# A change to a kernel

A Trainium2 kernel in raw Bass. Each change is traced through the code before it is run; then its result is given, and at the end why.

## The inputs

The reference program's inputs, by name, type and shape:

~~~text
x: float32 [8, 1024, 128]
adj: float32 [8, 1024, 1024]
nodemask: float32 [8, 1024]
L0_gnn_W: float32 [128, 128]
L0_gnn_a: float32 [4, 64]
L1_gnn_W: float32 [128, 128]
L1_gnn_b: float32 [128]
L1_gnn_a1: float32 [128]
L1_gnn_a2: float32 [128]
L1_gnn_att_b: float32 []
L2_gnn_W1: float32 [5, 128, 256]
L2_gnn_b1: float32 [5, 256]
L2_gnn_W2: float32 [5, 256, 128]
L2_gnn_b2: float32 [5, 128]
L2_gnn_fusion_w: float32 [5]
L3_gnn_W_q: float32 [128, 128]
L3_gnn_W_k: float32 [128, 128]
L3_gnn_W_v: float32 [128, 128]
L3_gnn_W_e: float32 [8, 1]
L3_gnn_W_o: float32 [128, 128]
~~~

## The kernel

This version passes the check below. Parts that the changes do not touch are left out, as marked.

~~~python
from contextlib import ExitStack
import concourse.bass as bass
import numpy as np
from concourse import mybir
ALU = mybir.AluOpType
ACT = mybir.ActivationFunctionType
F32 = mybir.dt.float32
BF16 = mybir.dt.bfloat16
AX_X = mybir.AxisListType.X
RMAX = bass.bass_isa.ReduceOp.max
P = 128
B, N, D = 8, 1024, 128
NT = N // P
# ... lines 14 to 18 left out
G, GN, DH = 5, 25, 256
GROUPS = [list(range(25)), [0, 1, 2, 3, 4, 5, 6, 7, 8], [0, 9, 10, 11, 12, 13, 14],
# ... lines 21 to 23 left out
EPS = 1e-5
# ... lines 25 to 44 stand in the diff
    return ({key: 5 + n % 3 for n, key in enumerate(keys)},
            {key: keys[n - 3] if n >= 3 else None for n, key in enumerate(keys)})
BANK, BEFORE = bank_plan()
def build(nc, a):
    with ExitStack() as ctx:
# ... lines 50 to 73 left out
        maskall = sb("maskall", [P, B * NT])
# ... lines 75 to 78 left out
        xr = sb("xr", [P, NT, D])
        yr = sb("yr", [P, NT, D])
# ... lines 81 to 84 left out
        v0_all = sb("v0", [P, NT * H0 * (D0 + 1) + C0 - D0 - 1])
        v0 = v0_all[:, 0:NT * H0 * (D0 + 1)].rearrange("p (t h c) -> p t h c", t=NT, h=H0)
# ... lines 87 to 89 left out
        tB = sb("tB", [P, NT, H0])
        tE = sb("tE", [P, NT, H0])
        tmx = sb("tmx", [P, H0])
        tall = sb("tall", [P, H0])
# ... lines 94 to 108 left out
        h25 = oT[:, 0, 0:G * 2 * GN].rearrange("p (g n) -> p g n", g=G * 2)
        f25 = sb("f25", [GN, D])
        flata = ringa[:].rearrange("p a n -> p (a n)")
        sup1 = flata[0:GN, 0:G * DH]
        sup2 = flata[0:GN, 2 * N:2 * N + G * D]
        o25 = flata[0:GN, 3 * N:3 * N + G * D].rearrange("p (g d) -> p g d", g=G)
        adjb = sb("adjb", [P, 2, HALF])
        neg = sb("neg", [P, 2, N], BF16)
        negT = sb("negT", [P, NT, N], BF16)
        x3 = sb("x3", [P, NT, D])
        qk_all = sb("qk", [P, 2, H3 * N], BF16)
        qk = qk_all[0:KQ + 1].rearrange("p s (h n) -> p s h n", h=H3)
        qs, ks = qk[:, 0], qk[:, 1]
        ring = sb("ring", [P, SLOTS, N])
        flat = ring[:].rearrange("p a n -> p (a n)")
        parts = flat[:, 0:3 * N].bitcast(BF16).rearrange("p (s c n) -> p s c n", s=2, c=3)
        rest = ring[:, 3:5]
# ... lines 126 to 132 left out
        x3T, o3n = oz[:, 0], oz[:, 1].rearrange("p (t d) -> p t d", t=NT)
# ... lines 134 to 139 left out
        mrow = ring[0:B * NT, 6, 0:P]
# ... lines 141 to 161 left out
        mask_ok = signal("mask_ok")
# ... lines 163 to 167 left out
        nadjT_ok = signal("nadjT_ok")
# ... lines 169 to 201 left out
        s1_ok = signal("s1_ok")
# ... lines 203 to 205 left out
        negT_ok = signal("negT_ok", head=1)
# ... lines 207 to 218 left out
        neg_ok = signal("neg_ok", 2 * NT, head=2)
# ... lines 220 to 235 left out
        shift_in = signal("shift_in", 16)
# ... lines 237 to 239 left out
        oT3_ok = signal("oT3_ok", 2)
# ... lines 241 to 253 left out
        def at(eng, b, s, k):
            if isinstance(b, int):
                return PER[s] * b + k + HEAD[s]
            value = registers[eng]
            eng.reg_mul(value, b[0], PER[s])
            eng.reg_add(value, value, PER[s] * b[1] + k + HEAD[s])
            return value
# ... lines 261 to 276 left out
        def turns(eng, early, late):
# ... lines 278 to 287 stand in the diff
        def _(sp):
            def load(dst, src, **how):
                sp.dma_start(dst, src, **how).then_inc(weights_in, 16)
            for n, name in enumerate(names):
                load(raw[:, n, :], a[name])
            load(ident[:], a["ident"])
            load(gpair[:], a["gpair"])
            load(grow[:], a["grow"])
            sp.wait_ge(setup_g, 1)
            for h in range(H0):
                for half in range(2):
                    load(ablk[D0 * h:D0 * h + D0, H0 * half + h:H0 * half + h + 1],
                         a["L0_gnn_a"][h, D0 * half:D0 * half + D0].rearrange("(d o) -> d o", o=1))
            for n, name in enumerate(["L1_gnn_a1", "L1_gnn_a2", "L1_gnn_b"]):
                load(acol[:, n:n + 1], a[name].rearrange("(d o) -> d o", o=1))
            load(b1x[:, 0:D], a["L1_gnn_b"].rearrange("(o d) -> o d", o=1))
            load(attb, a["L1_gnn_att_b"].rearrange("(o d) -> o d", o=1))
            load(w2a[:].rearrange("p (g e) -> p g e", g=G), a["L2_gnn_W1"].rearrange("g d e -> d g e"))
            load(b2a[:], a["L2_gnn_b1"].rearrange("g (c e) -> e (g c)", e=P), allow_slow_non_contiguous=True)
            load(w2b[:].rearrange("p (g c) d -> p g c d", g=G), a["L2_gnn_W2"].rearrange("g (c e) d -> e g c d", e=P))
            load(b2b[:], a["L2_gnn_b2"].rearrange("(o g) d -> o (g d)", o=1))
            load(fus, a["L2_gnn_fusion_w"].rearrange("(o g) -> o g", o=1).broadcast_to([GN, G]))
            load(web[:], a["L3_gnn_W_e"].rearrange("h o -> o h").broadcast_to([P, H3]))
            load(mrow, a["nodemask"].rearrange("b (t p) -> (b t) p", p=P))
# ... lines 312 to 338 stand in the diff
                    sp.wait_ge(part3_ok, at(sp, b, part3_ok, side + 1))
                    sp.dma_start(parts_d[side].rearrange("c p n -> p c n"), parts[:, side]).then_inc(parts_out, 16)
                sp.wait_ge(parts_out, at(sp, b, parts_out, 32))
                for g in range(2):
                    heads = slice(4 * g, 4 * g + 4)
                    for side in range(2):
                        for t, pair in enumerate(TERMS):
# ... lines 346 to 368 stand in the diff
        @block.gpsimd
        def _(pool):
# ... lines 371 to 376 left out
            pool.wait_ge(setup_g, 6)
# ... lines 378 to 383 stand in the diff
                pool.wait_ge(agr_ok, at(pool, b, agr_ok, 1))
                pool.tensor_tensor(agr[:], a25[:].unsqueeze(1).broadcast_to([GN, G, GN]), gpair[:], ALU.mult)\
# ... lines 386 to 406 stand in the diff
                        pool.wait_ge(y0_ok, at(pool, b, y0_ok, 1))
                    pool.tensor_tensor(
                        eh.rearrange("p t (h d) -> p t h d", h=2),
# ... lines 410 to 418 stand in the diff
                        pool.wait_ge(adjb_in[half], at(pool, b, adjb_in[half], 16 * (t + 1)))
# ... lines 420 to 441 stand in the diff
            act.wait_ge(setup_v, 5)
# ... lines 443 to 446 left out
            def early(b):
                def root(layer):
                    act.wait_ge(ln_aggr, at(act, b, ln_aggr, NT * (layer + 1)))
# ... lines 450 to 560 stand in the diff
            steps = [0]
# ... lines 562 to 575 left out
            step(nc.vector.tensor_copy(maskall[:], banks(2, 1)[:, 0:B * NT]))
# ... lines 577 to 591 left out
                                                op0=ALU.mult, op1=ALU.mult))
# ... lines 593 to 633 stand in the diff
                                dve.wait_ge(c_ok, at(dve, b, c_ok, h + 1))
                            if m >= 2 and q == 0:
                                dve.wait_ge(pv0, at(dve, b, pv0, m - 1))
# ... lines 637 to 643 stand in the diff
                    dve.wait_ge(o0_ps, at(dve, b, o0_ps, g + 1))
# ... lines 645 to 647 left out
                    nc.vector.scalar_tensor_tensor(out=den[:, :, mine], in0=emp[:, :, mine], scalar=float(N),
# ... lines 649 to 654 stand in the diff
                    dve.wait_ge(den0_ok, at(dve, b, den0_ok, 2 * g + 2))
# ... lines 656 to 668 stand in the diff
                        "p (t n) -> p t n", t=k)[:, :, D]).then_inc(s2_ok, 1)
                dve.wait_ge(agr_ok, at(dve, b, agr_ok, 2))
                nc.vector.reduce_sum(deg[:, 0], agr[:], AX_X).then_inc(deg_ok, 1)
                dve.wait_ge(deg_ok, at(dve, b, deg_ok, 1))
# ... lines 673 to 679 stand in the diff
                dve.wait_ge(dinv_ok, at(dve, b, dinv_ok, 2))
# ... lines 681 to 684 left out
# ... lines 685 to 698 stand in the diff
# ... lines 699 to 709 left out
                for o, t in sums:
# ... lines 711 to 730 stand in the diff
                                            ALU.max, ALU.mult).then_inc(o25_ok, 1)
                dve.wait_ge(o25_ok, at(dve, b, o25_ok, G))
# ... lines 733 to 745 stand in the diff
                    dve.wait_ge(mx_ok, at(dve, b, mx_ok, max(k - 1, 0)))
                    dve.wait_ge(mxs_ps, at(dve, b, mxs_ps, k + 1)).then_inc(waits_alone, 1)
                    nc.vector.tensor_tensor_reduce(
# ... lines 749 to 768 stand in the diff
                dve.wait_ge(sh_ok, at(dve, b, sh_ok, 1))
# ... lines 770 to 778 stand in the diff
# ... lines 779 to 781 left out
# ... lines 782 to 804 stand in the diff
# ... lines 805 to 808 left out
            tr(banks(2, 1)[:, 0:B * NT], mrow, ident[0:B * NT, 0:B * NT]).then_inc(setup_t, 1)
# ... lines 810 to 819 left out
# ... lines 820 to 825 stand in the diff
                        if u >= 3:
                            pe.wait_ge(adjT_ok, at(pe, b, adjT_ok, u - 2))
                        for j in range(4):
# ... lines 829 to 852 stand in the diff
                        elif g == 1:
                            pe.wait_ge(y0_ok, at(pe, b, y0_ok, 1))
                        for half in range(2):
# ... lines 856 to 865 stand in the diff
                            for q in range(2):
                                first = (H0 * t + 2 * g + q) * (D0 + 1)
                                last = mm(banks(half, 1)[C0 * q:C0 * (q + 1)], v0_all[:, first:first + C0],
# ... lines 869 to 881 stand in the diff
                for _, bank, t, k in threes():
                    for i in range(k):
                        out = bank[:, i * (D + 1):(i + 1) * (D + 1)]
# ... lines 885 to 891 stand in the diff
# ... lines 892 to 894 left out
# ... lines 895 to 941 stand in the diff
                        reader = {"max": mx_ok, "score": p3_ok, "shift": shT_ok}[what]
# ... lines 943 to 948 left out
                def scores(k):
                    g, t, q, half = unit(k)
                    out, cols = free(("score", k)), slice(half * HALF, (half + 1) * HALF)
                    mm(out, identb[:], negT[:, t, cols], start=True, stop=False)
                    mm(out, ks[:, 4 * g + q, t * P:(t + 1) * P], qs[:, 4 * g + q, cols], start=False, stop=True)\
# ... lines 954 to 959 stand in the diff
# ... lines 960 to 963 left out
# ... lines 964 to 1024 stand in the diff
        'L3_gnn_W_k', 'L3_gnn_W_v', 'L3_gnn_W_e', 'L3_gnn_W_o']
def shape_constants():
    pair = np.zeros((GN, G, GN), np.float32)
    row = np.zeros((GN, G), np.float32)
    for g, nodes in enumerate(GROUPS):
        row[nodes, g] = 1.0
        pair[np.ix_(nodes, [g], nodes)] = 1.0
    return {"ident": np.eye(P, dtype=np.float32), "gpair": pair, "grow": row}
def kernel(**inputs):
# ... lines 1034 to 1044 left out
    aps["out"] = nc.dram_tensor("out_nodes", (B, N, D), F32, kind="ExternalOutput").ap()
    build(nc, aps)
    return _run(nc, [arrays], core_ids=[0]).results[0]["out_nodes"]
~~~

## The check

Each version is built for the chip and then run in the instruction-level simulator with its race detector on. The run must end, and the outputs must be finite and agree with the reference within bounds. A version can fail by a data race, a semaphore race, a deadlock, NaN or inf, wrong values, a read of memory that it has not written, or a refusal by the build. The simulator fills memory that was never written with NaN and refuses most reads of bytes that still belong to an earlier tile.

## Change 1, to the kernel above

~~~diff
--- before.py
+++ after.py
@@ -25,20 +25,23 @@
 TERMS = [(0, 0), (0, 1), (1, 0), (1, 1), (0, 2), (2, 0)]
 KQ = D3 * len(TERMS)
 SLOTS = 7
-A_STAGES = ([("adj", t) for t in range(NT)] + ["h0", "tB"]
-            + [s for g in range(2) for s in [("c", g)] + [("p0", g, t) for t in range(NT)] + [("o", g)]]
-            + ["ln0", "h1", "s1", "att1", "ln1", "sup1", "h25", "sup2", "o25", "ln2"])
-B_STAGES = (["x3", "qk", "parts", "stack"] + [("max", t) for t in range(NT)]
-            + ["shift"] + [s for g in range(2) for s in [("att", g, t) for t in range(NT)] + [("end", g)]]
-            + ["on", "z", "ln3"])
+A_STAGES = (["load"] + [("adj", t) for t in range(NT)] + ["h0", "h0x", "tall", "tB", "v0"]
+            + [s for g in range(2) for s in [("c", g, 0), ("c", g, 1)] + [("p0", g, t) for t in range(NT)]
+               + [("o", g), ("y0", g)]]
+            + ["mean0", "ln0", "h1", "s1"] + [("att1", t) for t in range(NT)] + ["y1", "mean1", "ln1", "x25", "sup1", "h25",
+               "sup2", "o25", "f25", "mean2", "ln2", "negT"])
+B_STAGES = (["x3", "x3T", "qk", "rest", "parts", "stack"] + [("max", t, c) for t in range(NT) for c in range(4)]
+            + ["shift", "shift row"]
+            + [s for g in range(2) for s in [("att", g, t, c) for t in range(NT) for c in range(2)] + [("end", g)]]
+            + ["o3", "on", "z", "mean3", "ln3"])
 def merged():
     order, a = [], 0
     for n in range(len(B_STAGES)):
-        order.append("B")
-        while a < (len(A_STAGES) - 1) * (n + 1) // len(B_STAGES):
-            order.append("A")
+        order.append(("B", B_STAGES[n]))
+        while a < (len(A_STAGES) - 2) * (n + 1) // len(B_STAGES):
+            order.append(("A", A_STAGES[a]))
             a += 1
-    return order + ["A"]
+    return order + [("A", s) for s in A_STAGES[a:]]
 ORDER = merged()
 def bank_plan():
     keys = [("max", k) for k in range(16 * NT)] + [("shift", 0)] + [("score", k) for k in range(16 * NT)]
@@ -278,10 +281,12 @@
             for _ in early(0):
                 pass
             with eng.Fori(0, B - 1) as r:
-                stages = {"A": early((r, 1)), "B": late((r, 0))}
-                left = {"A": list(A_STAGES), "B": list(B_STAGES)}
-                for which in ORDER:
-                    assert next(stages[which]) == left[which].pop(0)
+                work = {"A": early((r, 1)), "B": late((r, 0))}
+                coming = {which: next(work[which]) for which in work}
+                for which, stage in ORDER:
+                    if coming[which] == stage:
+                        coming[which] = next(work[which], None)
+                assert coming == {"A": None, "B": None}
             for _ in late(B - 1):
                 pass
         @block.sync
@@ -312,27 +317,27 @@
             for s in (adjT_ps, agr_ok, ln_ok, negT_ok, neg_ok, mx_ok, sc_ps, y3_ok, stored, *stack_in):
                 sp.wait_ge(setup_v, SETUP_V).then_inc(s, HEAD[s])
             def early(b):
+                yield "load"
                 sp.wait_ge(ln_ok, at(sp, b, ln_ok, 0))
                 sp.dma_start(xr[:], of(x_d, b)).then_inc(x_in, 16)
                 for t in range(NT):
+                    yield "adj", t
                     sp.wait_ge(adjT_ps, at(sp, b, adjT_ps, 2 * t - 2))
                     sp.wait_ge(agr_ok, at(sp, b, agr_ok, 1 if t >= 2 else 0))
                     sp.dma_start(adja[:, t % 2], of(a["adj"], b)[t * P:(t + 1) * P]).then_inc(adja_in[t % 2], 16)
-                    yield "adj", t
-                for s in A_STAGES[NT:]:
-                    yield s
             def late(b):
+                yield "x3"
                 def load_adj(t):
                     for half in range(2):
                         sp.wait_ge(neg_ok, at(sp, b, neg_ok, 2 * t + half - 1))
                         sp.dma_start(adjb[:, half], of(a["adj"], b)[t * P:(t + 1) * P, half * HALF:(half + 1) * HALF])\
                             .then_inc(adjb_in[half], 16)
                 load_adj(0)
-                yield "x3"
+                yield "qk"
                 load_adj(1)
-                yield "qk"
+                yield "parts"
                 load_adj(2)
-                yield "parts"
+                yield "stack"
                 for g in range(2):
                     sp.wait_ge(stack_in[g], at(sp, b, stack_in[g], 0))
                 for side in range(2):
@@ -346,23 +351,16 @@
                             sp.dma_start(qk[D3 * t:D3 * t + D3, side, heads, :],
                                          parts_d[side, pair[side]].rearrange("(h d) n -> d h n", h=H3)[:, heads])\
                                 .then_inc(stack_in[g], 16)
-                yield "stack"
-                for t in range(NT):
+                for t in range(NT):
+                    yield "max", t, 0
                     if t + 3 < NT:
                         load_adj(t + 3)
-                    yield "max", t
+                yield "shift row"
                 sp.wait_ge(shT_ok, at(sp, b, shT_ok, 1))
                 sp.dma_start(qs[KQ:KQ + 1].rearrange("o h (t n) -> o (h t) n", n=P), shT[:]).then_inc(shift_in, 16)
-                yield "shift"
-                for g in range(2):
-                    for t in range(NT):
-                        yield "att", g, t
-                    yield "end", g
-                yield "on"
-                yield "z"
+                yield "ln3"
                 sp.wait_ge(ln3_ok, at(sp, b, ln3_ok, NT))
                 sp.dma_start(of(out_d, b), o3n).then_inc(stored, 16)
-                yield "ln3"
             turns(sp, early, late)
             sp.wait_ge(stored, at(sp, B, stored, 0))
         W_ALL = 16 * (len(names) + 3 + 2 * H0 + 3 + 1 + 1 + 4 + 2 + 1)
@@ -378,6 +376,7 @@
             pool.memset(v3[:, :, :, D3:D3 + 1], 1.0).then_inc(setup_g, 1)
             pool.wait_ge(setup_v, SETUP_V)
             def early(b):
+                yield "adj", 0
                 pool.wait_ge(adja_in[0], at(pool, b, adja_in[0], 16))
                 pool.wait_ge(ln_ok, at(pool, b, ln_ok, 0))
                 pool.tensor_tensor(a25[:], adja[0:GN, 0, 0:GN], ident[0:GN, 0:GN], ALU.add).then_inc(agr_ok, 1)
@@ -386,21 +385,17 @@
                     .then_inc(agr_ok, 1)
                 first = b * NT if isinstance(b, int) else (b[0] + b[1]) * NT
                 pool.tensor_copy(msk[:], maskall[:, bass.ds(first, NT)]).then_inc(mask_ok, 1)
-                for t in range(NT):
-                    yield "adj", t
-                yield "h0"
+                yield "tall"
                 pool.wait_ge(tmax_ok, at(pool, b, tmax_ok, 1)).then_inc(waits_alone, 1)
                 pool.partition_all_reduce(tall[:], tmx[:], P, RMAX).then_inc(tall_ok, 1)
+                yield "v0"
                 pool.wait_ge(tBE_ok, at(pool, b, tBE_ok, 2))
                 pool.wait_ge(h0_ok, at(pool, b, h0_ok, 3))
                 pool.tensor_tensor(v0[:, :, :, 0:D0], hx[:, :, 0:D].rearrange("p t (h d) -> p t h d", h=H0),
                                    tB[:].unsqueeze(3).broadcast_to([P, NT, H0, D0]), ALU.mult).then_inc(v0_ok, 1)
                 pool.tensor_copy(v0[:, :, :, D0:D0 + 1], tB[:].unsqueeze(3)).then_inc(v0_ok, 1)
-                yield "tB"
                 for g in range(2):
-                    yield "c", g
-                    for t in range(NT):
-                        yield "p0", g, t
+                    yield "y0", g
                     pool.wait_ge(emp_ok, at(pool, b, emp_ok, g + 1))
                     pool.wait_ge(hsum_ok, at(pool, b, hsum_ok, 1))
                     if g == 1:
@@ -410,9 +405,6 @@
                         emp[:, :, 2 * g:2 * g + 2].unsqueeze(3).broadcast_to([P, NT, 2, D0]),
                         hsum[:, C0 * g:C0 * g + C0].rearrange("p (h d) -> p h d", h=2).unsqueeze(1)
                         .broadcast_to([P, NT, 2, D0]), ALU.mult).then_inc(eh_ok, 1)
-                    yield "o", g
-                for s in A_STAGES[A_STAGES.index("ln0"):]:
-                    yield s
             def late(b):
                 def mask(t):
                     for half in range(2):
@@ -420,22 +412,19 @@
                         pool.wait_ge(mx_ok, at(pool, b, mx_ok, 2 * H3 * max(t - 1, 0))).then_inc(waits_alone, 1)
                         pool.tensor_scalar(neg[:, t % 2, half * HALF:(half + 1) * HALF], adjb[:, half], -1.0, BIG,
                                            ALU.add, ALU.mult).then_inc(neg_ok, 1)
+                yield "x3"
                 mask(0)
-                yield "x3"
+                yield "qk"
                 mask(1)
-                yield "qk"
+                yield "parts"
                 for side in range(2):
                     pool.wait_ge(part2_ok, at(pool, b, part2_ok, side + 1))
                     pool.tensor_tensor(parts[:, side, 2], rest[:, side], parts[:, side, 1], ALU.subtract)\
                         .then_inc(part3_ok, 1)
-                yield "parts"
-                yield "stack"
-                for t in range(NT):
+                for t in range(NT):
+                    yield "max", t, 3
                     if t + 2 < NT:
                         mask(t + 2)
-                    yield "max", t
-                for s in B_STAGES[B_STAGES.index("shift"):]:
-                    yield s
             turns(pool, early, late)
         @block.scalar
         def _(act):
@@ -450,111 +439,108 @@
                     nc.scalar.activation(sd[:], mv[:, :, 1], ACT.Sqrt, bias=epst[:, 0:1]).then_inc(ln_root, 1)
                 act.wait_ge(negT_ok, at(act, b, negT_ok, 0))
                 for t in range(NT):
+                    yield "adj", t
                     for part in range(2):
                         u = 2 * t + part
                         act.wait_ge(adjT_ps, at(act, b, adjT_ps, u + 1))
                         copy(adjT[:, 4 * part:4 * part + 4, t * P:(t + 1) * P],
                              banks(u % 3, 1).rearrange("p (j n) -> p j n", j=4), adjT_ok)
-                    yield "adj", t
+                yield "h0"
                 act.wait_ge(xT_ps, at(act, b, xT_ps, 1))
                 copy(xT[:], banks(0, 2), xT_ok)
+                yield "h0x"
                 act.wait_ge(t_ok, at(act, b, t_ok, 3))
                 for _, bank, t, k in threes():
                     copy(hx[:, t:t + k, 0:D],
                          bank[:, 0:k * (D + H0)].rearrange("p (t n) -> p t n", t=k)[:, :, 0:D], h0_ok)
-                yield "h0"
+                yield "v0"
                 act.wait_ge(hsum_ps, at(act, b, hsum_ps, 1))
                 copy(hsum[:], banks(2, 1)[:, 0:D], hsum_ok)
                 act.wait_ge(td_ok, at(act, b, td_ok, 1))
                 nc.scalar.activation(tB[:], tt[:], ACT.Exp, scale=0.2).then_inc(tBE_ok, 1)
                 nc.scalar.activation(tE[:], tt[:], ACT.Exp, scale=0.8).then_inc(tBE_ok, 1)
-                yield "tB"
                 for g in range(2):
                     for q in range(2):
+                        yield "c", g, q
                         act.wait_ge(c_relu, at(act, b, c_relu, 2 * g + q + 1))
                         nc.scalar.activation(cs[:, q], cs[:, q], ACT.Exp, scale=-0.8).then_inc(c_ok, 1)
-                    yield "c", g
-                    for t in range(NT):
-                        yield "p0", g, t
+                    yield "o", g
                     act.wait_ge(pv0, at(act, b, pv0, NT * (g + 1)))
                     copy(oT[:, g], banks(0, 2), oT0_ok)
-                    yield "o", g
+                yield "mean0"
                 root(0)
-                yield "ln0"
+                yield "h1"
                 act.wait_ge(xT_ps, at(act, b, xT_ps, 2))
                 copy(xT[:], banks(0, 2), xT_ok)
                 act.wait_ge(s2_ok, at(act, b, s2_ok, 3))
                 for _, bank, t, k in threes():
                     copy(hx[:, t:t + k, 0:D],
                          bank[:, 0:k * (D + 1)].rearrange("p (t n) -> p t n", t=k)[:, :, 0:D], h1_ok)
-                yield "h1"
+                yield "s1"
                 act.wait_ge(s1_ps, at(act, b, s1_ps, 1))
                 copy(cs[:, 0], banks(0, 2), s1_ok)
                 act.wait_ge(deg_ok, at(act, b, deg_ok, 3))
                 nc.scalar.activation(deg[:, 3], deg[:, 2], ACT.Sqrt).then_inc(degroot_ok, 1)
-                yield "s1"
-                act.wait_ge(s1_ok, at(act, b, s1_ok, 1))
-                for t in range(NT):
+                for t in range(NT):
+                    yield "att1", t
+                    if t == 0:
+                        act.wait_ge(s1_ok, at(act, b, s1_ok, 1))
                     if t >= 2:
                         act.wait_ge(p1_ok, at(act, b, p1_ok, t - 1))
                     nc.scalar.activation(oT[:, t % 2], cs[:, 0], ACT.Sigmoid, bias=s2[:, t:t + 1]).then_inc(sig_ok, 1)
-                yield "att1"
+                yield "mean1"
                 root(1)
-                yield "ln1"
+                yield "x25"
                 act.wait_ge(x25_ps, at(act, b, x25_ps, 1))
                 copy(x25T[:], banks(0, 1)[:, 0:GN], x25_ok)
+                yield "sup1"
                 act.wait_ge(sup1_ps, at(act, b, sup1_ps, 1))
                 copy(sup1, banks(0, 3)[0:GN, 0:G * DH], sup1_ok)
-                yield "sup1"
-                yield "h25"
+                yield "sup2"
                 act.wait_ge(sup2_ps, at(act, b, sup2_ps, 1))
                 copy(sup2, banks(1, 2)[0:GN, 0:G * D], sup2_ok)
-                yield "sup2"
-                yield "o25"
+                yield "mean2"
                 root(2)
-                yield "ln2"
             def late(b):
+                yield "x3T"
                 act.wait_ge(x3T_ps, at(act, b, x3T_ps, 1))
                 copy(x3T, banks(3, 2), x3T_ok)
-                yield "x3"
+                yield "qk"
                 for side, scale in enumerate([0.25, 1.0]):
                     act.wait_ge(qk_ps, at(act, b, qk_ps, side + 1))
                     copy(parts[:, side, 0], banks(5 - 2 * side, 2), part1_ok, scale)
+                yield "rest"
                 for side in range(2):
                     act.wait_ge(rest_ok, at(act, b, rest_ok, side + 1))
                     copy(parts[:, side, 1], rest[:, side], part2_ok)
-                yield "qk"
+                yield "parts"
                 act.wait_ge(v_ps, at(act, b, v_ps, 1))
                 copy(v3[:, :, :, 0:D3], banks(5, 2).rearrange("p (t h d) -> p t h d", t=NT, h=H3), v3_ok)
-                yield "parts"
-                yield "stack"
-                for t in range(NT):
-                    yield "max", t
+                yield "shift"
                 act.wait_ge(shT_ps, at(act, b, shT_ps, 1))
                 copy(shT[:], banks(BANK["shift", 0], 1)[0:H3 * NT, 0:P], shT_ok)
-                yield "shift"
                 for g in range(2):
                     for t in range(NT):
                         for k in range(8 * (NT * g + t), 8 * (NT * g + t + 1)):
+                            if k % 4 == 0:
+                                yield "att", g, t, k % 8 // 4
                             n, half = k // 2, k % 2
                             act.wait_ge(sc_ps, at(act, b, sc_ps, k + 1))
                             if n >= SLOTS and half == 0:
                                 act.wait_ge(pv3, at(act, b, pv3, (n - SLOTS) // 4 + 1))
                             nc.scalar.activation(ring[:, n % SLOTS, half * HALF:(half + 1) * HALF],
                                                  banks(BANK["score", k], 1), ACT.Exp).then_inc(p3_ok, 1)
-                        yield "att", g, t
+                    yield "end", g
                     act.wait_ge(pv3, at(act, b, pv3, NT * (g + 1)))
                     if g == 1:
                         act.wait_ge(stored, at(act, b, stored, 0))
                     copy(oz[:, g], banks(3, 2), oT3_ok)
-                    yield "end", g
+                yield "on"
                 act.wait_ge(onT_ps, at(act, b, onT_ps, 1))
                 copy(oz[:, 0], banks(3, 2), onT_ok)
-                yield "on"
-                yield "z"
+                yield "mean3"
                 act.wait_ge(ln3_aggr, at(act, b, ln3_aggr, NT))
                 nc.scalar.activation(sd3[:], mv3[:, :, 1], ACT.Sqrt, bias=epst[:, 0:1]).then_inc(ln3_root, 1)
-                yield "ln3"
             turns(act, early, late)
         @block.vector
         def _(dve):
@@ -593,41 +579,41 @@
             step(nc.vector.memset(qk[KQ:KQ + 1, :], 1.0))
             assert steps[0] == SETUP_V
             def early(b):
-                def norm(layer, src, out):
+                def means(layer, src):
                     for t in range(NT):
                         nc.vector.bn_stats(stats[:, t], src[:, t]).then_inc(ln_stats, 1)
                     dve.wait_ge(ln_stats, at(dve, b, ln_stats, NT * (layer + 1))).then_inc(waits_alone, 1)
                     for t in range(NT):
                         nc.vector.bn_aggr(mv[:, t], stats[:, t]).then_inc(ln_aggr, 1)
+                def norm(layer, src, out):
                     dve.wait_ge(ln_root, at(dve, b, ln_root, layer + 1))
                     nc.vector.reciprocal(sd[:], sd[:]).then_inc(ln_rec, 1)
                     dve.wait_ge(ln_rec, at(dve, b, ln_rec, layer + 1))
                     for t in range(NT):
                         nc.vector.tensor_scalar(out[:, t], src[:, t], mv[:, t, 0:1], sd[:, t:t + 1],
                                                 ALU.subtract, ALU.mult).then_inc(ln_ok, 1)
-                for t in range(NT):
-                    yield "adj", t
+                yield "h0x"
                 dve.wait_ge(h0_ps, at(dve, b, h0_ps, 1))
                 for _, bank, t, k in threes():
                     nc.vector.tensor_copy(tt[:, t:t + k], bank[:, 0:k * (D + H0)].rearrange(
                         "p (t n) -> p t n", t=k)[:, :, D:D + H0]).then_inc(t_ok, 1)
                 dve.wait_ge(t_ok, at(dve, b, t_ok, 3))
                 nc.vector.reduce_max(tmx[:], tt[:].rearrange("p t h -> p h t"), AX_X).then_inc(tmax_ok, 1)
-                yield "h0"
+                yield "tall"
                 dve.wait_ge(tall_ok, at(dve, b, tall_ok, 1))
                 nc.vector.tensor_tensor(tt[:], tt[:], tall[:].unsqueeze(1).broadcast_to([P, NT, H0]), ALU.subtract)\
                     .then_inc(td_ok, 1)
-                yield "tB"
                 for g in range(2):
                     for q in range(2):
+                        yield "c", g, q
                         h = 2 * g + q
                         dve.wait_ge(s0_ps, at(dve, b, s0_ps, h + 1))
                         nc.vector.tensor_scalar(cs[:, q], banks(0, 2), tall[:, h:h + 1], 0.0, ALU.add, ALU.max)\
                             .then_inc(c_relu, 1)
-                    yield "c", g
                     if g == 0:
                         dve.wait_ge(tBE_ok, at(dve, b, tBE_ok, 2))
                     for t in range(NT):
+                        yield "p0", g, t
                         for q in range(2):
                             m, h = NT * g + t, 2 * g + q
                             if t == 0:
@@ -637,7 +623,7 @@
                             nc.vector.scalar_tensor_tensor(
                                 out=ringa[:, 2 * (m % 2) + q], in0=cs[:, q], scalar=tE[:, t, h:h + 1], in1=adjT[:, t],
                                 op0=ALU.max, op1=ALU.mult).then_inc(p0_ok, 1)
-                        yield "p0", g, t
+                    yield "o", g
                     O0 = tiles(0).rearrange("p t (h c) -> p t h c", c=C0)
                     mine = slice(2 * g, 2 * g + 2)
                     y4 = yr[:, :, C0 * g:C0 * g + C0].rearrange("p t (h d) -> p t h d", h=2)
@@ -649,6 +635,7 @@
                                                    in1=O0[:, :, :, D0], op0=ALU.mult, op1=ALU.add).then_inc(den0_ok, 1)
                     dve.wait_ge(den0_ok, at(dve, b, den0_ok, 2 * g + 1))
                     nc.vector.reciprocal(den[:, :, mine], den[:, :, mine]).then_inc(den0_ok, 1)
+                    yield "y0", g
                     dve.wait_ge(eh_ok, at(dve, b, eh_ok, g + 1))
                     nc.vector.tensor_tensor(y4, O0[:, :, :, 0:D0], eh.rearrange("p t (h d) -> p t h d", h=2),
                                             ALU.add).then_inc(y0_ok, 1)
@@ -656,13 +643,15 @@
                     dve.wait_ge(y0_ok, at(dve, b, y0_ok, 2 * g + 1))
                     nc.vector.tensor_tensor(y4, y4, den[:, :, mine].unsqueeze(3).broadcast_to([P, NT, 2, D0]), ALU.mult)\
                         .then_inc(y0_ok, 1)
-                    yield "o", g
+                yield "mean0"
                 dve.wait_ge(x_in, at(dve, b, x_in, 16))
                 dve.wait_ge(y0_ok, at(dve, b, y0_ok, 4))
                 nc.vector.tensor_tensor(yr[:], yr[:], xr[:], ALU.add).then_inc(y0_ok, 1)
                 dve.wait_ge(y0_ok, at(dve, b, y0_ok, 5))
+                means(0, yr)
+                yield "ln0"
                 norm(0, yr, xr)
-                yield "ln0"
+                yield "h1"
                 dve.wait_ge(h1_ps, at(dve, b, h1_ps, 1))
                 for _, bank, t, k in threes():
                     nc.vector.tensor_copy(s2[:, t:t + k], bank[:, 0:k * (D + 1)].rearrange(
@@ -673,7 +662,7 @@
                 nc.vector.tensor_scalar(deg[:, 1], deg[:, 0], 0.0, None, ALU.is_equal).then_inc(deg_ok, 1)
                 dve.wait_ge(deg_ok, at(dve, b, deg_ok, 2))
                 nc.vector.tensor_tensor(deg[:, 2], deg[:, 0], deg[:, 1], ALU.add).then_inc(deg_ok, 1)
-                yield "h1"
+                yield "s1"
                 dve.wait_ge(degroot_ok, at(dve, b, degroot_ok, 1))
                 nc.vector.reciprocal(deg[:, 2], deg[:, 3]).then_inc(dinv_ok, 1)
                 nc.vector.tensor_scalar(deg[:, 0], deg[:, 1], -1.0, 1.0, ALU.mult, ALU.add).then_inc(dinv_ok, 1)
@@ -685,14 +674,16 @@
                 dve.wait_ge(nadjT_ps, at(dve, b, nadjT_ps, 1))
                 nc.vector.tensor_tensor(nT[:], banks(2, 1)[0:GN, 0:G * GN].rearrange("p (g n) -> p g n", g=G), dinv,
                                         ALU.mult).then_inc(nadjT_ok, 1)
-                yield "s1"
-                dve.wait_ge(mask_ok, at(dve, b, mask_ok, 1))
-                for t in range(NT):
+                for t in range(NT):
+                    yield "att1", t
+                    if t == 0:
+                        dve.wait_ge(mask_ok, at(dve, b, mask_ok, 1))
                     dve.wait_ge(sig_ok, at(dve, b, sig_ok, t + 1))
                     if t >= 4:
                         dve.wait_ge(pv1, at(dve, b, pv1, t - 3))
                     nc.vector.scalar_tensor_tensor(out=ringa[:, t % 4], in0=oT[:, t % 2], scalar=msk[:, t:t + 1],
                                                    in1=adjT[:, t], op0=ALU.mult, op1=ALU.mult).then_inc(p1_ok, 1)
+                yield "y1"
                 dve.wait_ge(pv1, at(dve, b, pv1, NT))
                 sums = [(bank[:, 0:k * (D + 1)].rearrange("p (t n) -> p t n", t=k), slice(t, t + k))
                         for _, bank, t, k in threes()]
@@ -711,20 +702,20 @@
                     nc.vector.tensor_tensor(yr[:, t], o[:, :, 0:D],
                                             fac[:, t].unsqueeze(2).broadcast_to([P, t.stop - t.start, D]), ALU.mult)\
                         .then_inc(y1_ok, 1)
-                yield "att1"
+                yield "mean1"
                 dve.wait_ge(y1_ok, at(dve, b, y1_ok, 3))
                 nc.vector.tensor_tensor(yr[:], yr[:], xr[:], ALU.add).then_inc(y1_ok, 1)
                 dve.wait_ge(y1_ok, at(dve, b, y1_ok, 4))
+                means(1, yr)
+                yield "ln1"
                 norm(1, yr, xr)
-                yield "ln1"
-                yield "sup1"
+                yield "h25"
                 dve.wait_ge(h25_ps, at(dve, b, h25_ps, 1))
                 nc.vector.tensor_tensor(h25, banks(0, 1)[:, 0:2 * G * GN].rearrange("p (g n) -> p g n", n=GN),
                                         b2a[:].unsqueeze(2).broadcast_to([P, 2 * G, GN]), ALU.add).then_inc(h25_ok, 1)
                 dve.wait_ge(h25_ok, at(dve, b, h25_ok, 1))
                 nc.vector.tensor_scalar(h25, h25, 0.0, None, ALU.max).then_inc(h25_ok, 1)
-                yield "h25"
-                yield "sup2"
+                yield "o25"
                 dve.wait_ge(o25_ps, at(dve, b, o25_ps, 1))
                 for g in range(G):
                     nc.vector.tensor_scalar(o25[:, g], banks(0, 2)[0:GN, g * D:(g + 1) * D], 0.0, gw[:, g:g + 1],
@@ -733,13 +724,15 @@
                 nc.vector.tensor_reduce(f25[:], o25[:].rearrange("p g d -> p d g"), AX_X, ALU.add).then_inc(o25_ok, 1)
                 dve.wait_ge(o25_ok, at(dve, b, o25_ok, G + 1))
                 nc.vector.tensor_tensor(xr[0:GN, 0], xr[0:GN, 0], f25[:], ALU.add).then_inc(o25_ok, 1)
-                yield "o25"
+                yield "mean2"
                 dve.wait_ge(o25_ok, at(dve, b, o25_ok, G + 2))
+                means(2, xr)
+                yield "ln2"
                 dve.wait_ge(y3_ok, at(dve, b, y3_ok, 0))
                 norm(2, xr, x3)
+                yield "negT"
                 dve.wait_ge(sc_ps, at(dve, b, sc_ps, 0))
                 nc.vector.tensor_scalar(negT[:], adjT[:], -1.0, BIG, ALU.add, ALU.mult).then_inc(negT_ok, 1)
-                yield "ln2"
             def late(b):
                 def maximum(k):
                     t, h, half = max_unit(k)
@@ -749,20 +742,20 @@
                         out=junk[:, k % 2], in0=banks(BANK["max", k], 1), in1=neg[:, t % 2, half * HALF:(half + 1) * HALF],
                         scale=1.0, scalar=-3e38, op0=ALU.add, op1=ALU.max,
                         accum_out=mx[:, half, h, t:t + 1]).then_inc(mx_ok, 1)
-                yield "x3"
+                yield "qk"
                 for side, scale in enumerate([0.25, 1.0]):
                     dve.wait_ge(part1_ok, at(dve, b, part1_ok, side + 1))
                     nc.vector.scalar_tensor_tensor(out=rest[:, side], in0=banks(5 - 2 * side, 2), scalar=scale,
                                                    in1=parts[:, side, 0], op0=ALU.mult, op1=ALU.subtract)\
                         .then_inc(rest_ok, 1)
-                yield "qk"
-                yield "parts"
-                yield "stack"
-                for t in range(NT):
-                    dve.wait_ge(neg_ok, at(dve, b, neg_ok, 2 * t + 2))
+                for t in range(NT):
                     for k in range(2 * H3 * t, 2 * H3 * (t + 1)):
+                        if k % 4 == 0:
+                            yield "max", t, k % 16 // 4
+                        if k % 16 == 0:
+                            dve.wait_ge(neg_ok, at(dve, b, neg_ok, 2 * t + 2))
                         maximum(k)
-                    yield "max", t
+                yield "shift"
                 wb = web[:].unsqueeze(2).broadcast_to([P, H3, NT])
                 dve.wait_ge(mx_ok, at(dve, b, mx_ok, 2 * H3 * NT))
                 nc.vector.tensor_tensor(sh[:], mx[:, 0], mx[:, 1], ALU.max).then_inc(sh_ok, 1)
@@ -770,9 +763,7 @@
                 nc.vector.tensor_tensor(sh[:], sh[:], wb, ALU.add).then_inc(sh_ok, 1)
                 dve.wait_ge(sh_ok, at(dve, b, sh_ok, 2))
                 nc.vector.tensor_tensor(sh[:], wb, sh[:], ALU.subtract).then_inc(sh_ok, 1)
-                yield "shift"
-                for s in B_STAGES[B_STAGES.index("shift") + 1:B_STAGES.index("on")]:
-                    yield s
+                yield "o3"
                 for g in range(2):
                     O3 = tiles(3 + 2 * g).rearrange("p t (h c) -> p t h c", c=C3)
                     heads = slice(4 * g, 4 * g + 4)
@@ -782,23 +773,23 @@
                     nc.vector.tensor_tensor(
                         o3n[:, :, C0 * g:C0 * g + C0].rearrange("p t (h d) -> p t h d", h=4), O3[:, :, :, 0:D3],
                         den3[:, :, heads].unsqueeze(3).broadcast_to([P, NT, 4, D3]), ALU.mult).then_inc(on_ok, 1)
-                yield "on"
+                yield "z"
                 dve.wait_ge(z_ps, at(dve, b, z_ps, 1))
                 nc.vector.tensor_tensor(o3n, tiles(5), x3[:], ALU.add).then_inc(y3_ok, 1)
-                yield "z"
+                yield "mean3"
                 dve.wait_ge(y3_ok, at(dve, b, y3_ok, 1))
                 for t in range(NT):
                     nc.vector.bn_stats(stat3[:, t], o3n[:, t]).then_inc(ln3_stats, 1)
                 dve.wait_ge(ln3_stats, at(dve, b, ln3_stats, NT)).then_inc(waits_alone, 1)
                 for t in range(NT):
                     nc.vector.bn_aggr(mv3[:, t], stat3[:, t]).then_inc(ln3_aggr, 1)
+                yield "ln3"
                 dve.wait_ge(ln3_root, at(dve, b, ln3_root, 1))
                 nc.vector.reciprocal(sd3[:], sd3[:]).then_inc(ln3_rec, 1)
                 dve.wait_ge(ln3_rec, at(dve, b, ln3_rec, 1))
                 for t in range(NT):
                     nc.vector.tensor_scalar(o3n[:, t], o3n[:, t], mv3[:, t, 0:1], sd3[:, t:t + 1],
                                             ALU.subtract, ALU.mult).then_inc(ln3_ok, 1)
-                yield "ln3"
             turns(dve, early, late)
         @block.tensor
         def _(pe):
@@ -820,6 +811,7 @@
             def early(b):
                 pe.wait_ge(ln_ok, at(pe, b, ln_ok, 0))
                 for i in range(NT):
+                    yield "adj", i
                     pe.wait_ge(adja_in[i % 2], at(pe, b, adja_in[i % 2], 16 * (i // 2 + 1)))
                     for part in range(2):
                         u = 2 * i + part
@@ -829,24 +821,25 @@
                             c = (4 * part + j) * P
                             last = tr(banks(u % 3, 1)[:, j * P:(j + 1) * P], adja[:, i % 2, c:c + P], ident[:])
                         last.then_inc(adjT_ps, 1)
-                    yield "adj", i
+                yield "h0"
                 pe.wait_ge(x_in, at(pe, b, x_in, 16))
                 pe.wait_ge(adjT_ok, at(pe, b, adjT_ok, 2 * NT))
                 turn_x(0, xr, xT_ps)
+                yield "h0x"
                 pe.wait_ge(xT_ok, at(pe, b, xT_ok, 1))
                 for _, bank, t, k in threes():
                     for i in range(k):
                         last = mm(bank[:, i * (D + H0):(i + 1) * (D + H0)], xT[:, (t + i) * P:(t + i + 1) * P], w0x[:],
                                   start=True, stop=True)
                 last.then_inc(h0_ps, 1)
-                yield "h0"
+                yield "tB"
                 pe.wait_ge(h0_ok, at(pe, b, h0_ok, 3))
                 for t in range(NT):
                     last = mm(banks(2, 1)[:, 0:D], ones[:], hx[:, t, 0:D], start=(t == 0), stop=(t == NT - 1))
                 last.then_inc(hsum_ps, 1)
-                yield "tB"
                 for g in range(2):
                     for q in range(2):
+                        yield "c", g, q
                         h = 2 * g + q
                         if q == 1:
                             pe.wait_ge(c_relu, at(pe, b, c_relu, h))
@@ -856,10 +849,10 @@
                             last = mm(banks(half, 1), w0s[:, h], xT[:, half * HALF:(half + 1) * HALF],
                                       start=True, stop=True)
                         last.then_inc(s0_ps, 1)
-                    yield "c", g
                     pe.wait_ge(c_relu, at(pe, b, c_relu, 2 * g + 2))
                     pe.wait_ge(v0_ok, at(pe, b, v0_ok, 2))
                     for t in range(NT):
+                        yield "p0", g, t
                         m = NT * g + t
                         pe.wait_ge(p0_ok, at(pe, b, p0_ok, 2 * (m + 1)))
                         for half in range(2):
@@ -869,13 +862,12 @@
                                           ringa[:, 2 * (m % 2) + q, half * HALF:(half + 1) * HALF],
                                           start=(t == 0), stop=(t == NT - 1))
                         last.then_inc(pv0, 1)
-                        yield "p0", g, t
+                    yield "o", g
                     pe.wait_ge(oT0_ok, at(pe, b, oT0_ok, g + 1)).then_inc(waits_alone, 1)
                     for t in range(NT):
                         last = tr(tiles(0)[:, t], oT[:, g, t * P:(t + 1) * P], ident[:])
                     last.then_inc(o0_ps, 1)
-                    yield "o", g
-                yield "ln0"
+                yield "h1"
                 pe.wait_ge(ln_ok, at(pe, b, ln_ok, NT))
                 turn_x(0, xr, xT_ps)
                 pe.wait_ge(xT_ok, at(pe, b, xT_ok, 2))
@@ -885,7 +877,7 @@
                         mm(out, ones[0:1, :], b1x[:], start=True, stop=False)
                         last = mm(out, xT[:, (t + i) * P:(t + i + 1) * P], w1x[:], start=False, stop=True)
                 last.then_inc(h1_ps, 1)
-                yield "h1"
+                yield "s1"
                 pe.wait_ge(s2_ok, at(pe, b, s2_ok, 3))
                 pe.wait_ge(h1_ok, at(pe, b, h1_ok, 3))
                 for half in range(2):
@@ -895,47 +887,47 @@
                 for g in range(G):
                     last = tr(banks(2, 1)[0:GN, g * GN:(g + 1) * GN], nadj[:, g], ident[0:GN, 0:GN])
                 last.then_inc(nadjT_ps, 1)
-                yield "s1"
-                pe.wait_ge(s1_ok, at(pe, b, s1_ok, 1))
-                pe.wait_ge(nadjT_ok, at(pe, b, nadjT_ok, 1))
                 for j in range(NT):
+                    yield "att1", j
+                    if j == 0:
+                        pe.wait_ge(s1_ok, at(pe, b, s1_ok, 1))
+                        pe.wait_ge(nadjT_ok, at(pe, b, nadjT_ok, 1))
                     pe.wait_ge(p1_ok, at(pe, b, p1_ok, j + 1))
                     for _, bank, t, k in threes():
                         for i in range(k):
                             last = mm(bank[:, i * (D + 1):(i + 1) * (D + 1)], ringa[:, j % 4, (t + i) * P:(t + i + 1) * P],
                                       hx[:, j], start=(j == 0 and i == 0), stop=(j == NT - 1), skip_group_check=True)
                     last.then_inc(pv1, 1)
-                yield "att1"
-                yield "ln1"
+                yield "x25"
                 pe.wait_ge(ln_ok, at(pe, b, ln_ok, 2 * NT)).then_inc(waits_alone, 1)
                 tr(banks(0, 1)[:, 0:GN], xr[0:GN, 0], ident[0:GN, 0:GN]).then_inc(x25_ps, 1)
+                yield "sup1"
                 pe.wait_ge(x25_ok, at(pe, b, x25_ok, 1))
                 for c in range(0, G * DH, HALF):
                     w = min(HALF, G * DH - c)
                     last = mm(banks(0, 3)[0:GN, c:c + w], x25T[:], w2a[:, c:c + w], start=True, stop=True)
                 last.then_inc(sup1_ps, 1)
-                yield "sup1"
+                yield "h25"
                 pe.wait_ge(sup1_ok, at(pe, b, sup1_ok, 1)).then_inc(waits_alone, 1)
                 for n in range(2 * G):
                     last = mm(banks(0, 1)[:, n * GN:(n + 1) * GN], sup1[:, n * P:(n + 1) * P], nT[:, n // 2],
                               start=True, stop=True)
                 last.then_inc(h25_ps, 1)
-                yield "h25"
+                yield "sup2"
                 pe.wait_ge(h25_ok, at(pe, b, h25_ok, 2))
                 for n in range(2 * G):
                     last = mm(banks(1, 2)[0:GN, n // 2 * D:(n // 2 + 1) * D], h25[:, n], w2b[:, n],
                               start=(n % 2 == 0), stop=(n % 2 == 1))
                 last.then_inc(sup2_ps, 1)
-                yield "sup2"
+                yield "o25"
                 pe.wait_ge(sup2_ok, at(pe, b, sup2_ok, 1)).then_inc(waits_alone, 1)
                 for g in range(G):
                     out = banks(0, 2)[0:GN, g * D:(g + 1) * D]
                     mm(out, ones[0:1, 0:GN], b2b[:, g * D:(g + 1) * D], start=True, stop=False)
                     last = mm(out, nT[:, g], sup2[:, g * D:(g + 1) * D], start=False, stop=True)
                 last.then_inc(o25_ps, 1)
-                yield "o25"
-                yield "ln2"
             def late(b):
+                yield "x3"
                 def free(key):
                     if BEFORE[key]:
                         what, k = BEFORE[key]
@@ -954,6 +946,8 @@
                         .then_inc(sc_ps, 1)
                 def values(m):
                     g, t = m // NT, m % NT
+                    if m == NT:
+                        pe.wait_ge(oT3_ok, at(pe, b, oT3_ok, 1))
                     pe.wait_ge(p3_ok, at(pe, b, p3_ok, 8 * (m + 1)))
                     for half in range(2):
                         for q in range(4):
@@ -964,61 +958,60 @@
                     last.then_inc(pv3, 1)
                 pe.wait_ge(ln_ok, at(pe, b, ln_ok, 3 * NT))
                 turn_x(3, x3, x3T_ps)
-                yield "x3"
+                yield "qk"
                 pe.wait_ge(x3T_ok, at(pe, b, x3T_ok, 1))
                 for side in range(2):
                     for half in range(2):
                         last = mm(banks(5 - 2 * side + half, 1), wT[:, side], x3T[:, half * HALF:(half + 1) * HALF],
                                   start=True, stop=True)
                     last.then_inc(qk_ps, 1)
-                yield "qk"
+                yield "parts"
                 pe.wait_ge(rest_ok, at(pe, b, rest_ok, 1))
                 for t in range(NT):
                     last = mm(banks(5, 2)[:, t * P:(t + 1) * P], x3T[:, t * P:(t + 1) * P], wT[:, 2], start=True, stop=True)
                 last.then_inc(v_ps, 1)
-                yield "parts"
-                yield "stack"
                 pe.wait_ge(v3_ok, at(pe, b, v3_ok, 1))
                 pe.wait_ge(rest_ok, at(pe, b, rest_ok, 2))
                 for g in range(2):
                     pe.wait_ge(stack_in[g], at(pe, b, stack_in[g], PER[stack_in[g]]))
                 for t in range(NT):
                     for k in range(2 * H3 * t, 2 * H3 * (t + 1)):
+                        if k % 4 == 0:
+                            yield "max", t, k % 16 // 4
                         for_max(k)
-                    yield "max", t
+                yield "shift"
                 bank = free(("shift", 0))
                 pe.wait_ge(sh_ok, at(pe, b, sh_ok, 3)).then_inc(waits_alone, 1)
                 tr(bank[0:H3 * NT, 0:P], sh[:].rearrange("p h t -> p (h t)"), ident[:]).then_inc(shT_ps, 1)
-                yield "shift"
-                pe.wait_ge(shift_in, at(pe, b, shift_in, 16))
-                pe.wait_ge(negT_ok, at(pe, b, negT_ok, 1))
                 for g in range(2):
-                    if g == 1:
-                        pe.wait_ge(oT3_ok, at(pe, b, oT3_ok, 1))
                     for t in range(NT):
                         for k in range(8 * (NT * g + t), 8 * (NT * g + t + 1)):
+                            if k % 4 == 0:
+                                yield "att", g, t, k % 8 // 4
+                            if k == 0:
+                                pe.wait_ge(shift_in, at(pe, b, shift_in, 16))
+                                pe.wait_ge(negT_ok, at(pe, b, negT_ok, 1))
                             scores(k)
                         if t >= 1:
                             values(NT * g + t - 1)
-                        yield "att", g, t
+                    yield "end", g
                     values(NT * g + NT - 1)
-                    yield "end", g
+                yield "o3"
                 pe.wait_ge(oT3_ok, at(pe, b, oT3_ok, 2))
                 pe.wait_ge(p3_ok, at(pe, b, p3_ok, 16 * NT))
                 for g in range(2):
                     for t in range(NT):
                         last = tr(tiles(3 + 2 * g)[:, t], oz[:, g, t * P:(t + 1) * P], ident[:])
                     last.then_inc(o3_ps, 1)
+                yield "on"
                 pe.wait_ge(on_ok, at(pe, b, on_ok, 2))
                 turn_x(3, o3n, onT_ps)
-                yield "on"
+                yield "z"
                 pe.wait_ge(onT_ok, at(pe, b, onT_ok, 1))
                 for t in range(NT):
                     last = mm(banks(5, 2)[:, t * P:(t + 1) * P], oz[:, 0, t * P:(t + 1) * P], wT[:, 3],
                               start=True, stop=True)
                 last.then_inc(z_ps, 1)
-                yield "z"
-                yield "ln3"
             turns(pe, early, late)
 _INS = ['x', 'adj', 'nodemask', 'L0_gnn_W', 'L0_gnn_a', 'L1_gnn_W', 'L1_gnn_b', 'L1_gnn_a1', 'L1_gnn_a2',
         'L1_gnn_att_b', 'L2_gnn_W1', 'L2_gnn_b1', 'L2_gnn_W2', 'L2_gnn_b2', 'L2_gnn_fusion_w', 'L3_gnn_W_q',
~~~

### Trace

1. Hunks in the diff's order.
 - Stage lists: A_STAGES and B_STAGES are cut finer. `ORDER` now holds (which, stage) pairs, and the last two A stages are kept behind all of B.
 - `turns`: an engine advances a generator only when its announced stage comes up. Yields move in front of the work they name.
 - SP: "load", "adj", `load_adj`, "stack", "shift row" and "ln3" are re-placed (adja, adjb, neg_ok, adja_in, adjb_in).
 - Pool: a25/agr, tall, v0, eh, `mask` and the parts subtraction are re-placed; `mask(t + 2)` goes to ("max", t, 3).
 - ACT: copies and exps get finer stages; the s1_ok wait moves into `t == 0`.
 - DVE: `norm` is split into `means` and `norm`; maxima go four to a stage.
 - PE: matching stages; the oT3_ok wait moves into `values`; the shift_in and negT_ok waits move to `k == 0`.

2. `turns`. `coming[which] = next(work[which], None)` runs one stage's body and stops at the next announced stage. Could an engine's list be out of step with A_STAGES or B_STAGES? SP yields "load", adj 0..7, then x3, qk, parts, stack, ("max", t, 0), "shift row", ln3, all in list order. Pool yields ("adj", 0), tall, v0, y0, and x3, qk, parts, ("max", t, 3). Both are ordered subsequences, so `assert coming == {"A": None, "B": None}` holds for them. ACT, DVE and PE follow the lists too.

3. The real order. A_STAGES has 1 + 8 + 5 + 2·12 + 4 + 8 + 6 + 6 = 62 entries, so 60 are spread. B_STAGES has 6 + 32 + 2 + 2·17 + 5 = 79. After B entry n, the number of A stages issued is 60(n+1)//79.
 - n=0 x3: 0. n=1 x3T: 1 (load). n=2 qk: 2 (adj 0). n=3 rest: 3 (adj 1). n=4 parts: 3. n=5 stack: 4 (adj 2).
 - n=6 max(0,0): 5 (adj 3). n=7 max(0,1): 6 (adj 4). n=8 max(0,2): 6. n=9 max(0,3): 7 (adj 5).
 - n=10 max(1,0): 8 (adj 6). n=11 max(1,1): 9 (adj 7).

 So adj 3 and adj 4 lie between max(0,0) and max(0,3).

4. DVE `means` and `norm`. Can B work between them spoil mv or sd? The late part uses `mv3`, `sd3` and `stat3`. ACT's `root` waits ln_aggr at NT*(layer+1), and `norm` waits ln_root at layer+1. In mean0, ACT and DVE share the stage and ln0 follows it. The split closes by those two waits.

5. PE oT3_ok. `values(NT)` is called at g=1, t=1 and first waits for oT3_ok 1; ACT posts that at ("end", 0). The scores of g=1, t=0 no longer wait, but they write banks 5 to 7 (`5 + n % 3`), not 3 and 4. For the ring, ACT at n=35 waits pv3 8, which is `values(7)` in ("end", 0). At n=39 it waits pv3 9, which is `values(8)` in the same stage. No cycle arises here.

6. Tail of A. ln2 waits `y3_ok` at (b, 0), which is the previous batch's z, and negT waits `sc_ps` at (b, 0). Both stand after every B stage because of the `- 2`. This is ordered correctly.

7. SP `load_adj` against pool `mask`. The load waits `neg_ok` at `2 * t + half - 1`, and HEAD 2 is pre-counted, so the argument is the number of mask halves done in this batch.
 - load_adj(0) at x3 asks for -1 and 0: previous batch's masks.
 - load_adj(1) at qk asks for 1 and 2: mask(0), which pool issues at x3.
 - load_adj(2) at parts asks for 3 and 4: mask(1), issued at qk.
 - load_adj(3) at ("max", 0, 0) asks for 5 and 6: mask(2).

 The pool issues mask(2) at ("max", 0, 3), three B stages later. The middle trip t=2 has the same form: load_adj(5) asks for 9, which is mask(4) at ("max", 2, 3). For t=5, 6 and 7 no load is issued.

8. What does mask(2) need? `pool.wait_ge(mx_ok, at(pool, b, mx_ok, 2 * H3 * max(t - 1, 0)))`: H3 is 8 (16·NT max keys), so it needs 16, all of tile 0's maxima. Each maximum waits for `mxs_ps` k+1 from PE. PE issues for_max 0..3 at max(0,0), 4..7 at max(0,1), 8..11 at max(0,2) and 12..15 at max(0,3).

9. Does SP owe anyone a transfer while it stands at max(0,0)? In iteration r=0, with late(0) and early(1), SP's next entry is adj 3: `sp.dma_start(adja[:, t % 2], ...)`, behind the blocked wait in the same instruction stream. PE's next entry after max(0,0) is also adj 3, which starts `pe.wait_ge(adja_in[i % 2], at(pe, b, adja_in[i % 2], 16 * (i // 2 + 1)))`. For i=3 that is adja_in[1] at 32 within batch 1. The adj 1 transfer supplies 16; the other 16 come only from the transfer SP has not issued.

10. Can PE pass that wait to reach for_max(4)? Each engine has its own instruction stream, and a wait blocks what follows it. The Trainium skill's TensorE page limits reordering to LDWEIGHTS pulled ahead of in-flight MATMULs, so for_max(4) stays behind. The program order of `turns` stands.

11. The ring of waits: SP waits neg_ok 5 (mask(2), half 0). Pool's mask(2) waits mx_ok 16. DVE's maximum(4) waits mxs_ps 5. PE's for_max(4) sits behind adja_in[1] 32. That increment is behind SP's wait. Could neg_ok 5 come from another writer? The printed `.then_inc(neg_ok, 1)` is only in `mask`, and SP's HEAD increments are the 2 already counted. Could adja_in[1] be raised elsewhere? In printed code only by SP's adj loads. The cycle has no exit. In the old code, load_adj(t+3) and mask(t+2) shared the one stage ("max", t), with no A stage inside it.

12. Remaining places, briefly. SP "stack" waits part3_ok, which pool posts at parts, an earlier stage. "shift row" waits shT_ok from ACT's "shift", also earlier. Pool tall and DVE tall share a stage and chain one way. PE att1 waits for s1_ok and nadjT_ok from s1. The left-out wait near nadj is not judged. No second cycle appears.

13. Forecast. The prologue early(0) holds no B work and should run. The first loop iteration should stop with SP at load_adj(3), pool at mask(2), DVE at maximum(4) and PE at adj 3. This does not depend on timing, and no race or wrong value is met before it. A deadlock is the expected result.

Verdict before the run: it deadlocks (chance of passing: 3 in 100).

### Result

The version deadlocked.

~~~text
DeadlockException: Deadlock detected!
simulate(): machine quiescent with 6 timeline(s) still parked — deadlock:
  Core 0: PE waits for SP, SP waits for PL, PL waits for DVE, DVE waits for PE.
  The program has branches, so an instruction said to be still to come may never run.
  Core 0: PE is stuck at I-8202 (FusedRegOps, just before kernel.py:822): adja_in_1 (Sem107) is 80 and must be >= 96. SP I-187 (DMACopy, kernel.py:327) adds 16 on each pass of its loop, and SP is stuck in that loop at I-7497; 3 more instructions would add to it.
  Core 0: SP is stuck at I-7497 (FusedRegOps, just before kernel.py:333): neg_ok (Sem170) is 6 and must be >= 7. PL I-514 (TensorScalarPtr, kernel.py:413) adds 1 on each pass of its loop, and PL is stuck in that loop at I-569; 31 more instructions would add to it.
  Core 0: PL is stuck at I-569 (EventSemaphore, just before kernel.py:413): mx_ok (Sem184) is 5 and must be >= 17. DVE I-8576 (ISA, kernel.py:741) adds 1 on each pass of its loop, and DVE is stuck in that loop at I-2441; 255 more instructions would add to it.
  Core 0: DVE is stuck at I-2441 (EventSemaphore, just before kernel.py:741): mxs_ps (Sem183) is 4 and must be >= 5. PE I-4748 (Matmult, kernel.py:939) adds 1 on each pass of its loop, and PE is stuck in that loop at I-8202; 255 more instructions would add to it.
  Core 0: ACT is stuck at I-888 (Activation, kernel.py:435): adjT_ps (Sem109) is 25 and must be >= 26. PE I-4689 (Matmult, kernel.py:822) adds 1 on each pass of its loop, and PE is stuck in that loop at I-8202; 15 more instructions would add to it.
~~~

## Trying a fix

Step 11's ring, built from steps 7 to 9: SP neg_ok 6 of 7, PL mx_ok 5 of 17, DVE mxs_ps 4 of 5, PE adja_in_1 80 of 96. SP's `yield "max", t, 0` must name pool's mask stage, so that adjacency transfers precede the wait.

~~~diff
--- before.py
+++ after.py
@@ -353,5 +353,5 @@
                                 .then_inc(stack_in[g], 16)
                 for t in range(NT):
-                    yield "max", t, 0
+                    yield "max", t, 3
                     if t + 3 < NT:
                         load_adj(t + 3)
~~~

SP now issues the adj transfers of the first three max stages before waiting for mask(t + 2). That mask needs tile t's maxima, which PE and DVE finish by ("max", t, 3), and adjb data loaded one tile earlier. The fourth maximum stage is still a B_STAGES entry in order. Counts and buffer guards stay unchanged. The main risk is a second fault, in the finer A and B interleaving or in left-out lines, that the deadlock hid. Chance of passing: 88 in 100.

The patched version passed the check.

The pass shows that the loop with the moved yield ends, with values in bounds and no race reported; the patched version was not run on a chip. It is a cure: `load_adj(t + 3)` keeps its waits, and SP meets them after it has issued the adj transfers that PE waits for before the rest of tile t's maxima. Mask order allowed no load before `mask(t + 2)` anyway, so only SP's earlier place for the load is given up. No other place needs mending.

## Why change 1 failed

The deciding rule comes from the code and the Trainium skill's overview: each engine runs its own stream, so a blocked wait holds all that follows in it, work of the other batch included. In the passing kernel `load_adj(t + 3)`, `mask(t + 2)` and all the maxima of t stood in one stage ("max", t), with no A stage inside. The waits are the kernel's own, so a chip would hang too (not run).

The trace in hindsight. The forecast of a deadlock was right. Step 11 decided it, built on the positions in step 3 and the waits in steps 7 to 10. One step is false. Step 12: "No second cycle appears." The same ring stands again at t = 1: ("adj", 6) follows ("max", 1, 0), where `load_adj(4)` needs 7 mask halves, `mask(3)` needs 32 maxima and is issued at ("max", 1, 3), and PE waits adja_in[0] at 64 within the batch before `for_max(20)`. No run reached it, since the first ring is met earlier, and the patched version removes it as well. The wait left out near `nadj` was set aside in step 12 and did not matter.

To carry over. When stages of two interleaved streams are cut finer, list for each engine's blocking wait the stage where its supplier is issued, and check that nothing the supplier needs, directly or through other engines, stands behind that wait in the blocked engine's own stream. Work of the other stream between the two stages is harmful only if the supplier depends on it.
